# A change to a kernel

A Trainium2 kernel in raw Bass. Each change is traced through the code before it is run; then its result is given, and at the end why.

## The inputs

The reference program's inputs, by name, type and shape:

~~~text
x: float32 [8, 256, 512]
ctx_2048: float32 [8, 256, 512]
mask_1x1xSxS2_fc1: float32 [1, 1, 256, 256]
mask_Bx1xSxS2_ff1: float32 [8, 1, 256, 256]
L0_xattn_Wq: float32 [256, 256]
L0_xattn_Wk: float32 [256, 256]
L0_xattn_Wv: float32 [256, 256]
L0_xattn_Wo: float32 [256, 256]
L0_xattn_ln_q_g: float32 [256]
L0_xattn_ln_q_b: float32 [256]
L0_xattn_ln_kv_g: float32 [256]
L0_xattn_ln_kv_b: float32 [256]
L0_xattn_ffn_ln_g: float32 [256]
L0_xattn_ffn_ln_b: float32 [256]
L0_xattn_W1: float32 [256, 512]
L0_xattn_b1: float32 [512]
L0_xattn_W2: float32 [512, 256]
L0_xattn_b2: float32 [256]
L1_xattn_ln1_s: float32 [512]
L1_xattn_ln1_b: float32 [512]
L1_xattn_w_qkv: float32 [512, 1536]
L1_xattn_b_qkv: float32 [1536]
L1_xattn_w_ao: float32 [512, 512]
L1_xattn_b_ao: float32 [512]
L1_xattn_ln2_s: float32 [512]
L1_xattn_ln2_b: float32 [512]
L1_xattn_w_q: float32 [512, 512]
L1_xattn_b_q: float32 [512]
L1_xattn_w_kv: float32 [512, 1024]
L1_xattn_b_kv: float32 [1024]
L1_xattn_w_co: float32 [512, 512]
L1_xattn_b_co: float32 [512]
L1_xattn_ln3_s: float32 [512]
L1_xattn_ln3_b: float32 [512]
L1_xattn_w1: float32 [512, 2048]
L1_xattn_b1: float32 [2048]
L1_xattn_w2: float32 [2048, 512]
L1_xattn_b2: float32 [512]
~~~

## The kernel

This version passes the check below. Parts that the changes do not touch are left out, as marked.

~~~python
from contextlib import ExitStack
import concourse.bass as bass
from concourse import mybir
F32 = mybir.dt.float32
F32R = mybir.dt.float32r
BF16 = mybir.dt.bfloat16
ALU = mybir.AluOpType
ACT = mybir.ActivationFunctionType
AX_X = mybir.AxisListType.X
P = 128
BANK = 512
EPS = 1e-5
HEADS = 16
class Signal:
    def __init__(self, ctx, nc, name, per, unit=1):
        self.sem = ctx.enter_context(nc.semaphore(name))
        self.per = per
        self.unit = unit
    def at(self, b, n):
        return b * (self.per * self.unit) + n * self.unit
class Banks:
    def __init__(self, ctx, nc, name, n, read, **order):
        self.n = n
        self.tile = ctx.enter_context(nc.psum_tensor(name, [P, n, BANK], F32))
        self.read = read
        self.order = order
    def bank(self, section, use):
        return self.tile[:, self.order[section].index(use) % self.n, :]
    def claim(self, eng, section, use, b, late=False):
        at = self.order[section].index(use)
        if late and section == "steady":
            b = b + 1
        if at >= self.n:
            signal, n, is_late = self.read[self.order[section][at - self.n]]
            batch = b - 1 if is_late and section == "steady" else b
            eng.wait_ge(signal.sem, signal.at(batch, n))
        elif section != "first":
            k = at % self.n
            batch = b - 1 if section == "steady" else b
            if section == "steady":
                for i, u in list(enumerate(self.order["first"]))[::-1]:
                    if i % self.n == k:
                        signal, n, _ = self.read[u]
                        eng.wait_ge(signal.sem, signal.at(0, n))
                        break
            signal, n, is_late = [self.read[u] for i, u in enumerate(self.order["steady"]) if i % self.n == k][-1]
            eng.wait_ge(signal.sem, signal.at(batch, 0 if is_late else n))
        return self.bank(section, use)
def rowwise(v, tiles):
    return v.rearrange("(t p) -> p t", t=tiles)
def first_layer(nc, sems, x, ctx_in, pos, ident_in, W, hid, scratch_q, scratch_k, scratch_m):
    B, C, T = x.shape
    CT = C // P
    TT = T // P
    DH = C // HEADS
    F = W["W1"].shape[1]
    FT = F // P
    SCALE = float(DH) ** -0.5
    GROUP = P // 32
    NG = HEADS // GROUP
    RING = GROUP + 1
    Q_PARTS = (0, 0, 1, 1, 0, 2)
    K_PARTS = (0, 1, 0, 1, 2, 0)
    ROWS = len(Q_PARTS) * DH
    ROWS_M = ROWS + 3
    with ExitStack() as ctx:
        def sb(name, shape, dt=F32):
            return ctx.enter_context(nc.sbuf_tensor("a_" + name, shape, dt))
        def sig(name, per, unit=1):
            return Signal(sems, nc, "a_" + name, per, unit)
# ... lines 71 to 77 left out
        ident = sb("ident", [P, P])
# ... lines 79 to 107 left out
        def filled(name, per):
# ... lines 109 to 128 left out
        v_filled = sig("v_filled", 2)
# ... lines 130 to 154 left out
        front = [("tok", s, u) for s in range(2) for u in range(2)]
# ... lines 156 to 161 left out
        late = tail1 + tail2 + tail3
        read = {("m",): (m_rest, 1)}
# ... lines 164 to 172 left out
        read = {u: (*r, u in late) for u, r in read.items()}
        banks = Banks(ctx, nc, "a_d", 3, read, first=front + front2 + attn,
                      steady=front + tail1 + front2 + tail2 + tail3 + attn, last=late)
        score = ctx.enter_context(nc.psum_tensor("a_score", [P, 2, 2, BANK], F32))
        ctxp = ctx.enter_context(nc.psum_tensor("a_ctxp", [P, BANK], F32))
# ... lines 178 to 180 left out
        def _(sp):
            def load(dst, src, columns=False):
                sp.dma_start(dst, src, allow_slow_non_contiguous=columns).then_inc(weights_in.sem, 16)
            for s, src in enumerate((x, ctx_in)):
                sp.dma_start(xin[s][:], src[0].rearrange("(c p) t -> p c t", p=P)).then_inc(x_in[s].sem, 16)
# ... lines 186 to 194 left out
            def steps(b, fetch):
                if fetch:
                    for s, src in enumerate((x, ctx_in)):
                        sp.wait_ge(tok_filled[s].sem, tok_filled[s].at(b, 2))
                        sp.dma_start(xin[s][:], src[b + 1].rearrange("(c p) t -> p c t", p=P)).then_inc(x_in[s].sem, 16)
# ... lines 200 to 204 left out
                for s, (st, scr, order) in enumerate(((qst, scratch_q, Q_PARTS), (kst, scratch_k, K_PARTS))):
                    sp.wait_ge(parts_out[s].sem, parts_out[s].at(b, 3))
                    for c, part in enumerate(order):
                        sp.dma_start(st[c * DH:(c + 1) * DH, :, :],
                                     scr[b, part].rearrange("(h d) n -> d h n", d=DH)).then_inc(stacked.sem, 16)
# ... lines 210 to 229 left out
        def _(pool):
# ... lines 231 to 247 left out
            def front(b):
# ... lines 249 to 258 left out
        def _(pe_):
# ... lines 260 to 279 left out
            def front_b(sec, b):
                turn_to_channels(sec, b, 0, tokn[0])
                turn_to_channels(sec, b, 1, tokn[1])
                for s, (name, w, src) in enumerate((("q", wq, qnT), ("k", wk, kvnT))):
                    pe_.wait_ge(chan_done[s].sem, chan_done[s].at(b, CT))
                    for m in range(CT):
                        bank = banks.claim(pe_, sec, (name, m), b)
                        for k in range(CT):
                            mm = nc.tensor.matmul(bank, w[:, k, m * P:(m + 1) * P], src[:, k, :],
                                                  start=(k == 0), stop=(k == CT - 1))
                        mm.then_inc(qk_filled.sem, 1)
                for u in range(2):
                    bank = banks.claim(pe_, sec, ("v", u), b)
                    for t in range(2):
                        at = (2 * u + t) * P
                        for k in range(CT):
                            mm = nc.tensor.matmul(bank[:, t * C:(t + 1) * C], kvnT[:, k, at:at + P], wv[:, k, :],
                                                  start=(k == 0), stop=(k == CT - 1))
                    mm.then_inc(v_filled.sem, 1)
            def row_maxima(b, h):
                if h == 0:
                    pe_.wait_ge(stacked.sem, stacked.at(b, 2 * len(Q_PARTS)))
                for p in range(2):
# ... lines 303 to 306 left out
                    for j in range(2):
                        q = (2 * p + j) * P
                        mm = nc.tensor.matmul(score[:, p, j, :], qst[0:ROWS, h, q:q + P], kst[0:ROWS, h, :],
                                              start=True, stop=True)
                    mm.then_inc(score_filled.sem, 1)
# ... lines 312 to 317 left out
            def shifted_scores(b, h):
                if h == 0:
                    pe_.wait_ge(m_in.sem, m_in.at(b, 1))
                for p in range(2):
                    if h:
                        pe_.wait_ge(exp_done.sem, exp_done.at(b, 2 * h + p - 1))
                    for j in range(2):
                        k = (2 * p + j) * P
                        mm = nc.tensor.matmul(score[:, p, j, :], kst[0:ROWS_M, h, k:k + P], qst[0:ROWS_M, h, :],
                                              start=True, stop=True)
                    mm.then_inc(score_filled.sem, 1)
            def weigh_values(b, g):
# ... lines 330 to 333 left out
                for k in range(TT):
                    for j in range(GROUP):
                        h = GROUP * g + j
                        mm = nc.tensor.matmul(ctxp[32 * j:32 * j + 32, :], vaug[:, k, h, :], pt[:, h % RING, k, :],
                                              start=(k == 0), stop=(k == TT - 1), tile_position=(0, 32 * j))
                mm.then_inc(pv_done.sem, 1)
# ... lines 340 to 354 left out
            def tail_a(sec, b):
# ... lines 356 to 363 left out
                for m in range(CT):
                    bank = banks.claim(pe_, sec, ("y", m), b, late=True)
                    for k in range(CT):
                        mm = nc.tensor.matmul(bank, wo[:, k, m * P:(m + 1) * P], ctxT[:, k, :],
                                              start=(k == 0), stop=(k == CT - 1))
                    mm.then_inc(y_filled.sem, 1)
# ... lines 370 to 373 left out
            def tail_c(sec, b, m):
                if m < FT:
# ... lines 376 to 378 left out
                    for k in range(CT):
                        mm = nc.tensor.matmul(bank, w1[:, k, m * P:(m + 1) * P], hT[:, k, :],
                                              start=(k == 0), stop=(k == CT - 1))
                    mm.then_inc(f1_filled.sem, 1)
                else:
# ... lines 384 to 387 left out
                    for k in range(FT):
                        mm = nc.tensor.matmul(bank, w2[:, k, m * P:(m + 1) * P], gT[:, k, :],
                                              start=(k == 0), stop=(k == FT - 1))
                    mm.then_inc(f2_filled.sem, 1)
# ... lines 392 to 413 left out
        def _(act):
            def to_channels(sec, b, s, dst):
                for c in range(CT):
                    act.wait_ge(chan_filled[s].sem, chan_filled[s].at(b, c + 1))
                    nc.scalar.activation(dst[:, c, :], banks.bank(sec, ("chan", s, c)), ACT.Identity,
                                         bias=shifts[:, s, c:c + 1], scale=gains[:, s, c:c + 1]).then_inc(chan_done[s].sem, 1)
            def front_b(sec, b):
                act.wait_ge(r_done.sem, r_done.at(b, 0))
                to_channels(sec, b, 0, qnT)
                act.wait_ge(v_filled.sem, v_filled.at(b, 0))
# ... lines 424 to 433 left out
                for u in range(2):
                    act.wait_ge(v_filled.sem, v_filled.at(b, u + 1))
# ... lines 436 to 438 left out
            def attention(sec, b):
                act.wait_ge(m_filled.sem, m_filled.at(b, 1))
                act.wait_ge(m_out.sem, m_out.at(b, 0))
                nc.scalar.activation(mparts[:, 0, :], banks.bank(sec, ("m",))[0:HEADS, :], ACT.Copy,
                                     scale=-1.0).then_inc(m_high.sem, 1)
                for h in range(HEADS):
                    act.wait_ge(pv_done.sem, pv_done.at(b, 0 if h < RING else (h - RING) // GROUP + 1))
                    for p in range(2):
                        act.wait_ge(score_filled.sem, score_filled.at(b, 2 * HEADS + 2 * h + p + 1))
                        nc.scalar.activation(pt[:, h % RING, 2 * p:2 * p + 2, :], score[:, p, :, :], ACT.Exp,
                                             scale=SCALE).then_inc(exp_done.sem, 1)
# ... lines 450 to 457 left out
            def tail_c(sec, b):
                act.wait_ge(f2_filled.sem, f2_filled.at(b, 0))
                for m in range(FT):
                    act.wait_ge(f1_filled.sem, f1_filled.at(b, m + 1))
                    nc.scalar.activation(gT[:, m, :], banks.bank(sec, ("f1", m)), ACT.Gelu,
                                         bias=b1[:, m:m + 1]).then_inc(g_done.sem, 1)
# ... lines 464 to 477 left out
        def _(dve):
            def normalise(sec, b, s):
# ... lines 480 to 484 left out
                nc.vector.drain()
                for t in range(TT):
                    last = nc.vector.bn_aggr(mv[:, s, t, :], stats[:, s, t, :])
                nc.vector.drain()
# ... lines 489 to 517 left out
            def divide_context(sec, b, g):
                dve.wait_ge(ctx_filled.sem, ctx_filled.at(b, g + 1))
                bank = banks.bank(sec, ("ctx", g)).rearrange("p (t j c) -> p t j c", t=TT, c=32)
                nc.vector.reciprocal(rsum[:, g, :, :], bank[:, :, :, DH]).then_inc(ctx_sum.sem, 1)
# ... lines 522 to 561 left out
            nc.vector.memset(vaug[:, :, :, DH:DH + 1], 1.0).then_inc(consts.sem, 1)
# ... lines 563 to 568 left out
            with dve.Fori(0, B - 1) as i:
                front_a("steady", i + 1)
                tail_a("steady", i)
                front_b("steady", i + 1)
                tail_b("steady", i)
                for h in range(HEADS):
                    row_maximum(i + 1, h)
                    if h in (HEADS - 4, HEADS - 2):
                        tail_c("steady", i, (h - HEADS + 4) // 2)
                attention("steady", i + 1)
# ... lines 579 to 582 left out
def attention_layer(nc, sems, hid, enc_in, masks, ident_in, W, mid_out, scratch):
    B, S, D = hid.shape
    KT = D // P
    TT = S // P
    DH = D // HEADS
    SCALE = float(DH) ** -0.5
# ... lines 589 to 592 left out
    ROWS = len(Q_PARTS) * DH
    HH = HEADS // 2
    G = 4
    NU = HEADS // G * TT
    SELF, CROSS = 0, 1
    def unit(u):
        half, rest = divmod(u, NU // 2)
        tile, four = divmod(rest, HH // G)
        return half, tile, four
    with ExitStack() as ctx:
        def sb(name, shape, dt=F32):
            return ctx.enter_context(nc.sbuf_tensor("b_" + name, shape, dt))
        def sig(name, per, unit=1):
            return Signal(sems, nc, "b_" + name, per, unit)
        wqkv = sb("wqkv", [P, KT, 3 * D])
        wkv = sb("wkv", [P, KT, 2 * D])
        wq2 = sb("wq2", [P, KT, D])
        wout = [sb(f"wout{a}", [P, KT, D]) for a in range(2)]
# ... lines 611 to 614 left out
        bkv = sb("bkv", [P, 2 * KT])
        bqs = sb("bqs", [P, 2, KT])
        bout = [sb(f"bout{a}", [P, D]) for a in range(2)]
        ident = sb("ident", [P, P])
        half = sb("half", [P, 1])
        mask = [sb(f"mask{a}", [P, TT, S]) for a in range(2)]
        minus = [sb(f"minus{a}", [P, TT, S]) for a in range(2)]
        xt = sb("xt", [P, TT, D])
        x1 = sb("x1", [P, TT, D])
        xn = sb("xn", [P, TT, D])
        enc = sb("enc", [P, TT, D])
        lnT = sb("lnT", [P, KT, S])
        encT = sb("encT", [P, KT, S])
# ... lines 628 to 631 left out
        full = sb("full", [P, KT, S])
        parts = sb("parts", [P, 2, KT, S], F32R)
        qst = sb("qst", [ROWS, 2, HH, S], F32R)
        kst = sb("kst", [ROWS, 2, HH, S], F32R)
        val = [sb(f"val{a}", [P, TT, D]) for a in range(2)]
        t = sb("t", [P, 2, G, S])
        nmax = sb("nmax", [P, NU, G])
# ... lines 639 to 645 stand in the diff
        weights_in = sig("weights_in", 1, 16)
        x_in = sig("x_in", 1, 16)
        enc_load = sig("enc_load", 1, 16)
        mask_in = sig("mask_in", 1, 16)
# ... lines 650 to 658 left out
        enc_filled = sig("enc_filled", 2)
        enc_done = sig("enc_done", 2)
        q_filled = [sig(f"q_filled{a}", 2) for a in range(2)]
        k_filled = [sig(f"k_filled{a}", 2) for a in range(2)]
        v_filled = [sig(f"v_filled{a}", TT) for a in range(2)]
        q_full = [sig(f"q_full{a}", KT) for a in range(2)]
        k_full = [sig(f"k_full{a}", KT) for a in range(2)]
        v_done = [sig(f"v_done{a}", TT) for a in range(2)]
        q_parts = [sig(f"q_parts{a}", 1) for a in range(2)]
        k_parts = [sig(f"k_parts{a}", 1) for a in range(2)]
        q_out = [sig(f"q_out{a}", 2, 16) for a in range(2)]
        k_out = [sig(f"k_out{a}", 2, 16) for a in range(2)]
        stacked = [[sig(f"stacked{a}{h}", 2 * len(Q_PARTS), 16) for h in range(2)] for a in range(2)]
        score_filled = [sig(f"score_filled{a}", NU) for a in range(2)]
        masked = [sig(f"masked{a}", NU) for a in range(2)]
        max_done = [sig(f"max_done{a}", NU) for a in range(2)]
        exp_done = [sig(f"exp_done{a}", NU) for a in range(2)]
# ... lines 676 to 703 stand in the diff
            read |= {("q", a, u): (q_full[a], 2 * u + 2) for u in range(2)}
            read |= {("k", a, u): (k_full[a], 2 * u + 2) for u in range(2)}
            read |= {("v", a, t_): (v_done[a], t_ + 1) for t_ in range(TT)}
            read |= {("pt", a, u, k): (pt_done[a], u * TT + k + 1) for u in range(NU) for k in range(TT)}
# ... lines 708 to 714 stand in the diff
        @block.sync
        def _(sp):
            def load(dst, src, columns=False):
                sp.dma_start(dst, src, allow_slow_non_contiguous=columns).then_inc(weights_in.sem, 16)
# ... lines 719 to 721 left out
            load(ident[:], ident_in)
# ... lines 723 to 727 left out
            load(bkv[:], rowwise(W["b_kv"], 2 * KT), True)
            for dst, n in ((wqkv, "w_qkv"), (wkv, "w_kv"), (wq2, "w_q"), (wout[0], "w_ao"), (wout[1], "w_co")):
                load(dst[:], W[n].rearrange("(k p) n -> p k n", p=P))
            for a, n in enumerate(("b_ao", "b_co")):
                load(bout[a][:], W[n].rearrange("(a n) -> a n", a=1).broadcast_to([P, D]))
            load(mask[0][:], tokens(masks[0][0, 0]))
            sp.dma_start(enc[:], tokens(enc_in[0])).then_inc(enc_load.sem, 16)
            sp.dma_start(mask[1][:], tokens(masks[1][0, 0])).then_inc(mask_in.sem, 16)
            def put(a, b, which):
                ready, out = (q_parts, q_out) if which == 0 else (k_parts, k_out)
# ... lines 738 to 741 left out
            def stack(a, b, h, kinds=(0, 1), first=False):
                if a == SELF:
                    if not first:
                        sp.wait_ge(score_filled[CROSS].sem, score_filled[CROSS].at(b - 1, (h + 1) * NU // 2))
                else:
                    sp.wait_ge(score_filled[SELF].sem, score_filled[SELF].at(b, (h + 1) * NU // 2))
                for which, (out, st, order) in enumerate(((q_out, qst, Q_PARTS), (k_out, kst, K_PARTS))):
# ... lines 749 to 751 left out
                    for c, part in enumerate(order):
                        sp.dma_start(st[c * DH:(c + 1) * DH, h, :, :].bitcast(F32),
                                     scratch[a][which][b, part, h * HH * DH:(h + 1) * HH * DH, :].rearrange(
                                         "(h d) n -> d h n", d=DH)).then_inc(stacked[a][h].sem, 16)
            def front_puts(b):
                put(SELF, b, 0)
                put(SELF, b, 1)
            def late_steps(b, more):
                if more:
                    sp.wait_ge(x_done[0].sem, x_done[0].at(b, TT))
                    sp.dma_start(xt[:], tokens(hid[b + 1])).then_inc(x_in.sem, 16)
                put(CROSS, b, 1)
                if more:
                    sp.wait_ge(enc_filled.sem, enc_filled.at(b, 2))
                    sp.dma_start(enc[:], tokens(enc_in[b + 1])).then_inc(enc_load.sem, 16)
                stack(CROSS, b, 0, (1,))
                stack(CROSS, b, 1, (1,))
                put(CROSS, b, 0)
                stack(CROSS, b, 0, (0,))
                stack(CROSS, b, 1, (0,))
                if more:
                    front_puts(b + 1)
                    stack(SELF, b + 1, 0)
                    stack(SELF, b + 1, 1)
                    sp.wait_ge(max_done[CROSS].sem, max_done[CROSS].at(b, NU))
# ... lines 777 to 780 left out
            stack(SELF, 0, 0, first=True)
            stack(SELF, 0, 1, first=True)
# ... lines 783 to 787 left out
        def _(pool):
# ... lines 789 to 791 left out
            def rsqrt(b, a):
                pool.wait_ge(var_done[a].sem, var_done[a].at(b, 1))
                nc.gpsimd.tensor_tensor(rstd[:, a, :], vare[:, a, :], half[:].broadcast_to([P, TT]),
                                        ALU.pow).then_inc(rstd_done[a].sem, 1)
            def add_bias(b, a, x):
                pool.wait_ge(xn_done[a].sem, xn_done[a].at(b, 1))
                nc.gpsimd.tensor_tensor(x[:], x[:], bout[a][:].unsqueeze(1).broadcast_to([P, TT, D]),
# ... lines 799 to 803 left out
                add_bias(i, 1, x1)
                rsqrt(i + 1, 0)
                add_bias(i + 1, 0, xt)
            rsqrt(B - 1, 1)
# ... lines 808 to 815 stand in the diff
                            k = 2 * u + j
# ... lines 817 to 838 stand in the diff
            def front_project(sec, b):
# ... lines 840 to 852 stand in the diff
                if u % (NU // 2) == 0:
                    pe.wait_ge(stacked[a][h].sem, stacked[a][h].at(b, 2 * len(Q_PARTS)))
                if u >= 2:
                    pe.wait_ge(masked[a].sem, masked[a].at(b, u - 1))
                elif a == CROSS:
                    pe.wait_ge(masked[SELF].sem, masked[SELF].at(b, NU - 1 + u))
                elif not first:
                    pe.wait_ge(masked[CROSS].sem, masked[CROSS].at(b - 1, NU - 1 + u))
                for j in range(G):
                    hh = four * G + j
                    mm = nc.tensor.matmul(score[:, u % 2, j // 2, (j % 2) * S:(j % 2 + 1) * S],
# ... lines 864 to 870 stand in the diff
                        bank = banks.claim(pe, sec, ("pt", a, u, k), b, late=True)
                        for j in range(G):
                            last = nc.tensor.transpose(bank[:, j * P:(j + 1) * P], pr[:, u % 2, j, k * P:(k + 1) * P], ident[:])
                        last.then_inc(pt_filled[a].sem, 1)
                def weigh(u):
                    h, q, four = unit(u)
                    pe.wait_ge(pt_done[a].sem, pt_done[a].at(b, (u + 1) * TT))
                    if u == 0:
                        pe.wait_ge(v_done[a].sem, v_done[a].at(b, TT))
                    bank = banks.claim(pe, sec, ("w", a, u), b, late=True)
                    for k in range(TT):
                        for j in range(G):
                            head = (h * HH + four * G + j) * DH
# ... lines 884 to 891 stand in the diff
                        scores(b, a, u + 2)
# ... lines 893 to 898 stand in the diff
                by_token(sec, b, ("o", a), wout[a], 0, cxT, o_filled[a], True)
            def second(sec, b):
                pe.wait_ge(xn_done[1].sem, xn_done[1].at(b, 1))
                turn(sec, b, ("turn", 1), xn, turn_filled[1])
                pe.wait_ge(ln_done[1].sem, ln_done[1].at(b, KT))
                project(sec, b, ("q", 1), wq2, 0, lnT, q_filled[1], True)
            pe.wait_ge(weights_in.sem, 16 * WEIGHTS)
            front_turn("first", 0)
            front_project("first", 0)
            front_values("first", 0)
# ... lines 909 to 915 stand in the diff
                if more:
                    front_turn(sec, b + 1)
                    front_project(sec, b + 1)
# ... lines 919 to 929 stand in the diff
            late_steps("last", B - 1, False)
        @block.scalar
        def _(act):
            def turned(sec, b, a):
                for k in range(KT):
                    act.wait_ge(turn_filled[a].sem, turn_filled[a].at(b, k // 2 + 1))
# ... lines 936 to 943 stand in the diff
                                         bias=bias[:, k:k + 1], scale=scale).then_inc(done[a].sem, 1)
            def front(sec, b, first):
                if not first:
                    act.wait_ge(q_filled[1].sem, q_filled[1].at(b - 1, 2))
                turned(sec, b, 0)
                if not first:
                    act.wait_ge(q_parts[1].sem, q_parts[1].at(b - 1, 1))
# ... lines 951 to 968 stand in the diff
                    act.wait_ge(pt_filled[a].sem, pt_filled[a].at(b, (u - 1) * TT))
                elif a == CROSS:
                    act.wait_ge(pt_filled[SELF].sem, pt_filled[SELF].at(b, (NU - 1 + u) * TT))
                elif not first:
                    act.wait_ge(pt_filled[CROSS].sem, pt_filled[CROSS].at(b - 1, (NU - 1 + u) * TT))
                for j in range(G):
# ... lines 975 to 981 stand in the diff
                        if k == 0:
                            if u >= 2:
                                act.wait_ge(pv_done[a].sem, pv_done[a].at(b, u - 1))
                        nc.scalar.activation(pt[:, u % 2, k, :], banks.bank(sec, ("pt", a, u, k)), ACT.Copy).then_inc(pt_done[a].sem, 1)
                exponentials(b, a, 1)
                for u in range(NU):
# ... lines 988 to 993 stand in the diff
                    act.wait_ge(cx_done[a].sem, cx_done[a].at(b, k // 2 * (NU // 2) + NU // 2 - 1 + k % 2))
                    nc.scalar.activation(cxT[:, k, :], cxT[:, k, :], ACT.Identity, bias=bias[:, k:k + 1]).then_inc(cxT_done[a].sem, 1)
            def second(sec, b):
                turned(sec, b, 1)
                act.wait_ge(k_parts[1].sem, k_parts[1].at(b, 1))
                biased(sec, b, "q", 1, q_filled, q_full, bqs[:, 1, :], SCALE)
            act.wait_ge(weights_in.sem, 16 * WEIGHTS)
            act.wait_ge(set_up.sem, 2)
            front("first", 0, True)
# ... lines 1003 to 1020 stand in the diff
            late_steps("last", B - 1, False)
        @block.vector
        def _(dve):
            def normalise(b, a, x):
                for t_ in range(TT):
                    nc.vector.bn_stats(stats[:, a, t_, :], x[:, t_, :])
                nc.vector.drain()
                for t_ in range(TT):
                    last = nc.vector.bn_aggr(mv[:, a, t_, :], stats[:, a, t_, :])
                nc.vector.drain()
                nc.vector.tensor_scalar(vare[:, a, :], mv[:, a, :, 1], EPS, None, ALU.add).then_inc(var_done[a].sem, 1)
            def apply(b, a, x):
                dve.wait_ge(rstd_done[a].sem, rstd_done[a].at(b, 1))
                for t_ in range(TT):
                    last = nc.vector.tensor_scalar(xn[:, t_, :], x[:, t_, :], mv[:, a, t_, 0:1], rstd[:, a, t_:t_ + 1],
                                                   ALU.subtract, ALU.mult)
                last.then_inc(xn_done[a].sem, 1)
            def split(b, full_done, ready, out, out_count):
                dve.wait_ge(full_done.sem, full_done.at(b, KT))
                if out is not None:
                    dve.wait_ge(out.sem, out_count)
                nc.vector.tensor_copy(parts[:, 0], full[:])
                nc.vector.drain()
                nc.vector.tensor_tensor(parts[:, 1], full[:], parts[:, 0].bitcast(F32), ALU.subtract).then_inc(ready.sem, 1)
# ... lines 1045 to 1051 left out
            def front_split(b, first):
                if first:
                    split(b, q_full[0], q_parts[0], None, 0)
                else:
                    split(b, q_full[0], q_parts[0], q_out[1], q_out[1].at(b - 1, 2))
                split(b, k_full[0], k_parts[0], q_out[0], q_out[0].at(b, 2))
            def negative(b):
                nc.vector.tensor_scalar(minus[1][:], mask[1][:], 1.0, MASKED, ALU.subtract, ALU.mult).then_inc(minus_done.sem, 1)
            def soften(b, a, u, first=False):
# ... lines 1061 to 1064 left out
                elif a == CROSS:
                    dve.wait_ge(exp_done[SELF].sem, exp_done[SELF].at(b, NU - 1 + u))
                elif not first:
                    dve.wait_ge(exp_done[CROSS].sem, exp_done[CROSS].at(b - 1, NU - 1 + u))
                nc.vector.tensor_tensor(t[:, u % 2], score[:, u % 2].rearrange("p x (y n) -> p (x y) n", y=2),
                                        mask[a][:, q, :].unsqueeze(1).broadcast_to([P, G, S]), ALU.mult).then_inc(masked[a].sem, 1)
                nc.vector.drain()
                for j in range(G):
                    last = nc.vector.tensor_tensor_reduce(t[:, u % 2, j, :], t[:, u % 2, j, :], minus[a][:, q, :], -1.0, HUGE,
                                                          ALU.add, ALU.min, accum_out=nmax[:, u, j:j + 1])
                last.then_inc(max_done[a].sem, 1)
# ... lines 1076 to 1084 stand in the diff
                    if u == 0 and a == CROSS:
                        dve.wait_ge(o_filled[SELF].sem, o_filled[SELF].at(b, TT))
                    bank = banks.bank(sec, ("w", a, u))
                    nc.vector.tensor_copy(spread[:, u % 2, :], bank[:, P:2 * P])
                    nc.vector.drain()
                    nc.vector.tensor_tensor(cxT[:, 2 * h + four, q * P:(q + 1) * P], bank[:, 0:P], spread[:, u % 2, :],
                                            ALU.mult).then_inc(cx_done[a].sem, 1)
                invert(0)
                for u in range(2, NU):
# ... lines 1094 to 1099 stand in the diff
            def output(sec, b, a):
                dve.wait_ge(x_biased[a].sem, x_biased[a].at(b, 1))
                if a == SELF:
                    dve.wait_ge(x_out.sem, x_out.at(b, 0))
                x = xt if a == SELF else x1
                for t_ in range(TT):
                    dve.wait_ge(o_filled[a].sem, o_filled[a].at(b, t_ + 1))
                    nc.vector.tensor_tensor(x1[:, t_, :], banks.bank(sec, ("o", a, t_)), x[:, t_, :], ALU.add).then_inc(x_done[a].sem, 1)
# ... lines 1108 to 1118 left out
            front_split(0, True)
            soften(0, SELF, 0, first=True)
            soften(0, SELF, 1, first=True)
            def late_steps(sec, b, more):
# ... lines 1123 to 1129 stand in the diff
                    front_norm(b + 1)
                split(b, q_full[1], q_parts[1], k_out[1], k_out[1].at(b, 2))
                if more:
                    front_apply(b + 1, False)
                    front_split(b + 1, False)
                dve.wait_ge(minus_done.sem, minus_done.at(b, 1))
                soften(b, CROSS, 0)
                soften(b, CROSS, 1)
                attend(sec, b, CROSS)
                if more:
                    soften(b + 1, SELF, 0)
                    soften(b + 1, SELF, 1)
                output(sec, b, CROSS)
            with dve.Fori(0, B - 1) as i:
                late_steps("steady", i, True)
            late_steps("last", B - 1, False)
def network_layer(nc, sems, mid_in, ident_in, W, out):
    B, S, D = mid_in.shape
    KT = D // P
    TT = S // P
    F = W["w1"].shape[1]
    FT = F // P
    with ExitStack() as ctx:
        def sb(name, shape, dt=F32):
            return ctx.enter_context(nc.sbuf_tensor("c_" + name, shape, dt))
        def sig(name, per, unit=1):
            return Signal(sems, nc, "c_" + name, per, unit)
        w1 = sb("w1", [P, KT, F])
        w2 = sb("w2", [P, FT, D])
# ... lines 1159 to 1161 left out
        b2 = sb("b2", [P, D])
        ident = sb("ident", [P, P])
        half = sb("half", [P, 1])
        xt = sb("xt", [P, TT, D])
        xn = sb("xn", [P, TT, D])
        xb = sb("xb", [P, TT, D])
# ... lines 1168 to 1171 left out
        lnT = sb("lnT", [P, KT, S])
        gT = sb("gT", [P, FT, S])
        res = sb("res", [P, TT, D])
# ... lines 1175 to 1189 left out
        turns = [("turn", u) for u in range(2)]
        ups = [("f1", u) for u in range(FT // 2)]
        downs = [("f2", t_) for t_ in range(TT)]
        read = {("turn", u): (ln_done, 2 * u + 2, False) for u in range(2)}
        read |= {("f1", u): (g_done, 2 * u + 2, True) for u in range(FT // 2)}
        read |= {("f2", t_): (res_done, t_ + 1, True) for t_ in range(TT)}
        banks = Banks(ctx, nc, "c_d", 6, read, first=turns, steady=ups + turns + downs, last=ups + downs)
# ... lines 1197 to 1200 left out
        def _(sp):
            def load(dst, src, columns=False):
                sp.dma_start(dst, src, allow_slow_non_contiguous=columns).then_inc(weights_in.sem, 16)
# ... lines 1204 to 1221 left out
        def _(pool):
# ... lines 1223 to 1225 left out
            with pool.Fori(0, B) as b:
                pool.wait_ge(var_done.sem, var_done.at(b, 1))
                nc.gpsimd.tensor_tensor(rstd[:], vare[:], half[:].broadcast_to([P, TT]), ALU.pow).then_inc(rstd_done.sem, 1)
                pool.wait_ge(xn_done.sem, xn_done.at(b, 1))
                pool.wait_ge(res_done.sem, res_done.at(b, 0))
                nc.gpsimd.tensor_tensor(xb[:], xt[:], b2[:].unsqueeze(1).broadcast_to([P, TT, D]), ALU.add).then_inc(xb_done.sem, 1)
        @block.tensor
        def _(pe):
            def turn(sec, b):
                pe.wait_ge(xn_done.sem, xn_done.at(b, 1))
                for u in range(2):
                    bank = banks.claim(pe, sec, ("turn", u), b)
                    for j in range(2):
                        for t_ in range(TT):
                            k = 2 * u + j
                            last = nc.tensor.transpose(bank[:, (j * TT + t_) * P:(j * TT + t_ + 1) * P],
                                                       xn[:, t_, k * P:(k + 1) * P], ident[:])
                    last.then_inc(turn_filled.sem, 1)
            def up(sec, b):
                pe.wait_ge(ln_done.sem, ln_done.at(b, KT))
                for u in range(FT // 2):
                    bank = banks.claim(pe, sec, ("f1", u), b, late=True)
                    for j in range(2):
                        m = (2 * u + j) * P
                        for k in range(KT):
                            mm = nc.tensor.matmul(bank[:, j * S:(j + 1) * S], w1[:, k, m:m + P], lnT[:, k, :],
                                                  start=(k == 0), stop=(k == KT - 1))
                    mm.then_inc(f1_filled.sem, 1)
            def down(sec, b):
                pe.wait_ge(g_done.sem, g_done.at(b, FT))
                for t_ in range(TT):
                    bank = banks.claim(pe, sec, ("f2", t_), b, late=True)
                    for k in range(FT):
                        mm = nc.tensor.matmul(bank, gT[:, k, t_ * P:(t_ + 1) * P], w2[:, k, :],
                                              start=(k == 0), stop=(k == FT - 1))
                    mm.then_inc(f2_filled.sem, 1)
# ... lines 1262 to 1271 left out
        def _(act):
            def turned(sec, b):
                act.wait_ge(f1_filled.sem, f1_filled.at(b, 0))
                for k in range(KT):
                    act.wait_ge(turn_filled.sem, turn_filled.at(b, k // 2 + 1))
                    nc.scalar.activation(lnT[:, k, :], banks.bank(sec, ("turn", k // 2))[:, (k % 2) * S:(k % 2 + 1) * S],
                                         ACT.Identity, bias=shift[:, k:k + 1], scale=gain[:, k:k + 1]).then_inc(ln_done.sem, 1)
            def gelu(sec, b):
                act.wait_ge(f2_filled.sem, f2_filled.at(b, 0))
                for m in range(FT):
                    act.wait_ge(f1_filled.sem, f1_filled.at(b, m // 2 + 1))
                    nc.scalar.activation(gT[:, m, :], banks.bank(sec, ("f1", m // 2))[:, (m % 2) * S:(m % 2 + 1) * S],
                                         ACT.Gelu_apprx_tanh, bias=b1[:, m:m + 1]).then_inc(g_done.sem, 1)
# ... lines 1285 to 1291 left out
        def _(dve):
            def normalise(b):
# ... lines 1294 to 1296 left out
                nc.vector.drain()
                for t_ in range(TT):
                    last = nc.vector.bn_aggr(mv[:, t_, :], stats[:, t_, :])
                nc.vector.drain()
# ... lines 1301 to 1307 left out
            def add(sec, b):
                dve.wait_ge(xb_done.sem, xb_done.at(b, 1))
                dve.wait_ge(x_out.sem, x_out.at(b, 0))
                for t_ in range(TT):
                    dve.wait_ge(f2_filled.sem, f2_filled.at(b, t_ + 1))
                    nc.vector.tensor_tensor(res[:, t_, :], banks.bank(sec, ("f2", t_)), xb[:, t_, :], ALU.add).then_inc(res_done.sem, 1)
# ... lines 1314 to 1323 left out
def build(nc, a, out):
    x = a["x"]
    B, C, T = x.shape
# ... lines 1327 to 1367 left out
~~~

## The check

Each version is built for the chip and then run in the instruction-level simulator with its race detector on. The run must end, and the outputs must be finite and agree with the reference within bounds. A version can fail by a data race, a semaphore race, a deadlock, NaN or inf, wrong values, a read of memory that it has not written, or a refusal by the build. The simulator fills memory that was never written with NaN and refuses most reads of bytes that still belong to an earlier tile.

## Change 1, to the kernel above

~~~diff
--- before.py
+++ after.py
@@ -639,7 +639,6 @@
         pr = sb("pr", [P, 2, G, S])
         esum = sb("esum", [P, NU, G])
         inverse = sb("inverse", [P, NU, G])
-        wide = sb("wide", [P, 2, G, DH])
         spread = sb("spread", [P, 2, P])
         pt = sb("pt", [P, 2, TT, G * P])
         cxT = sb("cxT", [P, KT, S])
@@ -676,28 +675,31 @@
         pt_filled = [sig(f"pt_filled{a}", NU * TT) for a in range(2)]
         pt_done = [sig(f"pt_done{a}", NU * TT) for a in range(2)]
         pv_done = [sig(f"pv_done{a}", NU) for a in range(2)]
-        wide_done = [sig(f"wide_done{a}", NU) for a in range(2)]
+        inverse_done = [sig(f"inverse_done{a}", NU) for a in range(2)]
         cx_done = [sig(f"cx_done{a}", NU) for a in range(2)]
         cxT_done = [sig(f"cxT_done{a}", KT) for a in range(2)]
         o_filled = [sig(f"o_filled{a}", TT) for a in range(2)]
         x_done = [sig(f"x_done{a}", TT) for a in range(2)]
         x_out = sig("x_out", 1, 16)
         front = [("turn", 0, u) for u in range(2)] + [("q", 0, u) for u in range(2)]
-        front += [("k", 0, u) for u in range(2)] + [("v", 0, t_) for t_ in range(TT)]
-        encode = [("enc", u) for u in range(2)]
-        encode += [("k", 1, u) for u in range(2)] + [("v", 1, t_) for t_ in range(TT)]
-        def attend_uses(a):
+        front += [("k", 0, u) for u in range(2)]
+        front_values = [("v", 0, t_) for t_ in range(TT)]
+        encode = [("v", 1, t_) for t_ in range(TT)]
+        def attend_uses(a, fill):
             uses = []
             for u in range(NU):
                 uses += [("pt", a, u, k) for k in range(TT)] + ([("w", a, u - 1)] if u else [])
+                uses += [f for f, at in fill.items() if at == u]
             return uses + [("w", a, NU - 1)]
+        SELF_FILL = {("enc", 0): 0, ("enc", 1): 1, ("k", 1, 0): 2, ("k", 1, 1): 4}
+        CROSS_FILL = {("v", 0, 0): 1, ("v", 0, 1): 3}
         def output_uses(a):
             return [("o", a, t_) for t_ in range(TT)]
         second = [("turn", 1, u) for u in range(2)] + [("q", 1, u) for u in range(2)]
-        before = attend_uses(0) + output_uses(0) + encode + second
-        late = before + attend_uses(1) + output_uses(1)
+        before = attend_uses(0, SELF_FILL) + output_uses(0) + encode + second
+        late = before + attend_uses(1, {}) + output_uses(1)
         order_last = late
-        order_steady = before + front + attend_uses(1) + output_uses(1)
+        order_steady = before + front + attend_uses(1, CROSS_FILL) + output_uses(1)
         read = {("enc", u): (enc_done, u + 1) for u in range(2)}
         for a in range(2):
             read |= {("turn", a, u): (ln_done[a], 2 * u + 2) for u in range(2)}
@@ -708,7 +710,7 @@
             read |= {("w", a, u): (cx_done[a], u + 1) for u in range(NU)}
             read |= {("o", a, t_): (x_done[a], t_ + 1) for t_ in range(TT)}
         read = {u: (*r, u in late) for u, r in read.items()}
-        banks = Banks(ctx, nc, "b_d", 4, read, first=front, steady=order_steady, last=order_last)
+        banks = Banks(ctx, nc, "b_d", 4, read, first=front + front_values, steady=order_steady, last=order_last)
         score = ctx.enter_context(nc.psum_tensor("b_score", [P, 2, 2, BANK], F32))
         WEIGHTS = 16
         block = ctx.enter_context(nc.Block())
@@ -808,8 +810,8 @@
             add_bias(B - 1, 1, x1)
         @block.tensor
         def _(pe):
-            def turn(sec, b, use, src, filled):
-                for u in range(2):
+            def turn(sec, b, use, src, filled, us=range(2)):
+                for u in us:
                     bank = banks.claim(pe, sec, use + (u,), b, late=use != ("turn", 0))
                     for j in range(2):
                         for t_ in range(TT):
@@ -817,22 +819,25 @@
                             last = nc.tensor.transpose(bank[:, (j * TT + t_) * P:(j * TT + t_ + 1) * P],
                                                        src[:, t_, k * P:(k + 1) * P], ident[:])
                     last.then_inc(filled.sem, 1)
-            def project(sec, b, use, w, col, src, filled, is_late):
-                for u in range(2):
-                    bank = banks.claim(pe, sec, use + (u,), b, late=is_late)
-                    for j in range(2):
-                        m = col + (2 * u + j) * P
-                        for k in range(KT):
-                            mm = nc.tensor.matmul(bank[:, j * S:(j + 1) * S], w[:, k, m:m + P], src[:, k, :],
-                                                  start=(k == 0), stop=(k == KT - 1))
-                    mm.then_inc(filled.sem, 1)
-            def by_token(sec, b, use, w, col, src, filled, is_late):
-                for t_ in range(TT):
-                    bank = banks.claim(pe, sec, use + (t_,), b, late=is_late)
+            def project(sec, b, use, w, col, src, filled, is_late, steps=range(4)):
+                for n in steps:
+                    u, j = divmod(n, 2)
+                    bank = banks.claim(pe, sec, use + (u,), b, late=is_late) if j == 0 else banks.bank(sec, use + (u,))
+                    m = col + n * P
                     for k in range(KT):
+                        mm = nc.tensor.matmul(bank[:, j * S:(j + 1) * S], w[:, k, m:m + P], src[:, k, :],
+                                              start=(k == 0), stop=(k == KT - 1))
+                    if j == 1:
+                        mm.then_inc(filled.sem, 1)
+            def by_token(sec, b, use, w, col, src, filled, is_late, steps=range(2 * TT)):
+                for n in steps:
+                    t_, j = divmod(n, 2)
+                    bank = banks.claim(pe, sec, use + (t_,), b, late=is_late) if j == 0 else banks.bank(sec, use + (t_,))
+                    for k in range(j * KT // 2, (j + 1) * KT // 2):
                         mm = nc.tensor.matmul(bank, src[:, k, t_ * P:(t_ + 1) * P], w[:, k, col:col + D],
                                               start=(k == 0), stop=(k == KT - 1))
-                    mm.then_inc(filled.sem, 1)
+                    if j == 1:
+                        mm.then_inc(filled.sem, 1)
             def front_turn(sec, b):
                 pe.wait_ge(xn_done[0].sem, xn_done[0].at(b, 1))
                 turn(sec, b, ("turn", 0), xn, turn_filled[0])
@@ -840,13 +845,21 @@
                 pe.wait_ge(ln_done[0].sem, ln_done[0].at(b, KT))
                 project(sec, b, ("q", 0), wqkv, 0, lnT, q_filled[0], False)
                 project(sec, b, ("k", 0), wqkv, D, lnT, k_filled[0], False)
-            def front_values(sec, b):
-                by_token(sec, b, ("v", 0), wqkv, 2 * D, lnT, v_filled[0], False)
+            def front_values(sec, b, steps=range(2 * TT)):
+                by_token(sec, b, ("v", 0), wqkv, 2 * D, lnT, v_filled[0], False, steps)
+            def self_fill(sec, b, u):
+                if u < 2:
+                    if u == 0:
+                        pe.wait_ge(enc_load.sem, enc_load.at(b, 1))
+                    turn(sec, b, ("enc",), enc, enc_filled, (u,))
+                elif u < 6:
+                    if u == 2:
+                        pe.wait_ge(enc_done.sem, enc_done.at(b, 2))
+                    project(sec, b, ("k", 1), wkv, 0, encT, k_filled[1], True, (u - 2,))
+            def cross_fill(sec, b, u):
+                if 1 <= u < 5:
+                    front_values(sec, b, (u - 1,))
             def encode(sec, b):
-                pe.wait_ge(enc_load.sem, enc_load.at(b, 1))
-                turn(sec, b, ("enc",), enc, enc_filled)
-                pe.wait_ge(enc_done.sem, enc_done.at(b, 2))
-                project(sec, b, ("k", 1), wkv, 0, encT, k_filled[1], True)
                 by_token(sec, b, ("v", 1), wkv, D, encT, v_filled[1], True)
             def scores(b, a, u, first=False):
                 h, q, four = unit(u)
@@ -864,7 +877,7 @@
                                           qst[:, h, hh, q * P:(q + 1) * P], kst[:, h, hh, :],
                                           start=True, stop=True)
                 mm.then_inc(score_filled[a].sem, 1)
-            def attend(sec, b, a):
+            def attend(sec, b, a, fill=None, fill_b=None):
                 def turn_probs(u):
                     pe.wait_ge(exp_done[a].sem, exp_done[a].at(b, u + 1))
                     for k in range(TT):
@@ -884,8 +897,8 @@
                             nc.tensor.matmul(bank[j * DH:(j + 1) * DH, 0:P], val[a][:, k, head:head + DH],
                                              pt[:, u % 2, k, j * P:(j + 1) * P],
                                              start=(k == 0), stop=(k == TT - 1), tile_position=(0, j * DH))
-                    pe.wait_ge(wide_done[a].sem, wide_done[a].at(b, u + 1))
-                    mm = nc.tensor.transpose(bank[:, P:2 * P], wide[:, u % 2].rearrange("p a b -> p (a b)"), ident[:])
+                    pe.wait_ge(inverse_done[a].sem, inverse_done[a].at(b, u + 1))
+                    mm = nc.tensor.transpose(bank[:, P:2 * P], inverse[:, u, :].unsqueeze(2).broadcast_to([P, G, DH]), ident[:])
                     mm.then_inc(pv_done[a].sem, 1)
                 for u in range(NU):
                     if u + 2 < NU:
@@ -893,6 +906,8 @@
                     turn_probs(u)
                     if u:
                         weigh(u - 1)
+                    if fill:
+                        fill(sec, fill_b, u)
                 weigh(NU - 1)
             def output(sec, b, a):
                 pe.wait_ge(cxT_done[a].sem, cxT_done[a].at(b, KT))
@@ -909,7 +924,7 @@
             scores(0, SELF, 0, first=True)
             scores(0, SELF, 1, first=True)
             def late_steps(sec, b, more):
-                attend(sec, b, SELF)
+                attend(sec, b, SELF, self_fill, b)
                 output(sec, b, SELF)
                 encode(sec, b)
                 second(sec, b)
@@ -919,11 +934,11 @@
                 scores(b, CROSS, 0)
                 scores(b, CROSS, 1)
                 if more:
-                    front_values(sec, b + 1)
-                attend(sec, b, CROSS)
-                if more:
+                    attend(sec, b, CROSS, cross_fill, b + 1)
                     scores(b + 1, SELF, 0)
                     scores(b + 1, SELF, 1)
+                else:
+                    attend(sec, b, CROSS)
                 output(sec, b, CROSS)
             with pe.Fori(0, B - 1) as i:
                 late_steps("steady", i, True)
@@ -936,8 +951,8 @@
                     bank = banks.bank(sec, ("turn", a, k // 2))
                     nc.scalar.activation(lnT[:, k, :], bank[:, (k % 2) * S:(k % 2 + 1) * S], ACT.Identity,
                                          bias=shifts[:, a, k:k + 1], scale=gains[:, a, k:k + 1]).then_inc(ln_done[a].sem, 1)
-            def biased(sec, b, use, a, filled, done, bias, scale):
-                for k in range(KT):
+            def biased(sec, b, use, a, filled, done, bias, scale, tiles=range(KT)):
+                for k in tiles:
                     act.wait_ge(filled[a].sem, filled[a].at(b, k // 2 + 1))
                     bank = banks.bank(sec, (use, a, k // 2))
                     nc.scalar.activation(full[:, k, :], bank[:, (k % 2) * S:(k % 2 + 1) * S], ACT.Identity,
@@ -951,18 +966,22 @@
                 biased(sec, b, "q", 0, q_filled, q_full, bqs[:, 0, :], SCALE)
                 act.wait_ge(q_parts[0].sem, q_parts[0].at(b, 1))
                 biased(sec, b, "k", 0, k_filled, k_full, bqkv[:, KT:2 * KT], 1.0)
-            def values(sec, b, a):
-                for t_ in range(TT):
+            def values(sec, b, a, tiles=range(TT)):
+                for t_ in tiles:
                     act.wait_ge(v_filled[a].sem, v_filled[a].at(b, t_ + 1))
                     nc.scalar.activation(val[a][:, t_, :], banks.bank(sec, ("v", a, t_)), ACT.Copy).then_inc(v_done[a].sem, 1)
-            def encode(sec, b):
-                for u in range(2):
+            def self_fill(sec, b, u):
+                if u < 2:
                     act.wait_ge(enc_filled.sem, enc_filled.at(b, u + 1))
                     nc.scalar.activation(encT[:, 2 * u:2 * u + 2, :], banks.bank(sec, ("enc", u)).rearrange("p (k n) -> p k n", k=2),
                                          ACT.Copy).then_inc(enc_done.sem, 1)
-                act.wait_ge(k_parts[0].sem, k_parts[0].at(b, 1))
-                biased(sec, b, "k", 1, k_filled, k_full, bkv[:, 0:KT], 1.0)
-                values(sec, b, 1)
+                elif u in (3, 5):
+                    if u == 3:
+                        act.wait_ge(k_parts[0].sem, k_parts[0].at(b, 1))
+                    biased(sec, b, "k", 1, k_filled, k_full, bkv[:, 0:KT], 1.0, (u - 3, u - 2))
+            def cross_fill(sec, b, u):
+                if u in (2, 4):
+                    values(sec, b, 0, (u // 2 - 1,))
             def exponentials(b, a, u, first=False):
                 act.wait_ge(max_done[a].sem, max_done[a].at(b, u + 1))
                 if u >= 2:
@@ -975,7 +994,7 @@
                     last = nc.scalar.activation(pr[:, u % 2, j, :], t[:, u % 2, j, :], ACT.Exp, scale=-1.0,
                                                 bias=nmax[:, u, j:j + 1], accum_out=esum[:, u, j:j + 1])
                 last.then_inc(exp_done[a].sem, 1)
-            def attend(sec, b, a):
+            def attend(sec, b, a, fill=None, fill_b=None):
                 def keep(u):
                     for k in range(TT):
                         act.wait_ge(pt_filled[a].sem, pt_filled[a].at(b, u * TT + k + 1))
@@ -988,6 +1007,8 @@
                     keep(u)
                     if u + 2 < NU:
                         exponentials(b, a, u + 2)
+                    if fill:
+                        fill(sec, fill_b, u)
             def output(sec, b, a):
                 bias = bqkv[:, 2 * KT:3 * KT] if a == SELF else bkv[:, KT:2 * KT]
                 for k in range(KT):
@@ -1003,18 +1024,18 @@
             values("first", 0, 0)
             exponentials(0, SELF, 0, first=True)
             def late_steps(sec, b, more):
-                attend(sec, b, SELF)
+                attend(sec, b, SELF, self_fill, b)
                 output(sec, b, SELF)
-                encode(sec, b)
+                values(sec, b, 1)
                 second(sec, b)
                 if more:
                     front(sec, b + 1, False)
                 exponentials(b, CROSS, 0)
                 if more:
-                    values(sec, b + 1, 0)
-                attend(sec, b, CROSS)
-                if more:
+                    attend(sec, b, CROSS, cross_fill, b + 1)
                     exponentials(b + 1, SELF, 0)
+                else:
+                    attend(sec, b, CROSS)
                 output(sec, b, CROSS)
             with act.Fori(0, B - 1) as i:
                 late_steps("steady", i, True)
@@ -1076,9 +1097,7 @@
             def attend(sec, b, a):
                 def invert(u):
                     dve.wait_ge(exp_done[a].sem, exp_done[a].at(b, u + 1))
-                    nc.vector.reciprocal(inverse[:, u, :], esum[:, u, :])
-                    nc.vector.drain()
-                    nc.vector.tensor_copy(wide[:, u % 2], inverse[:, u, :].unsqueeze(2).broadcast_to([P, G, DH])).then_inc(wide_done[a].sem, 1)
+                    nc.vector.reciprocal(inverse[:, u, :], esum[:, u, :]).then_inc(inverse_done[a].sem, 1)
                 def divide(u):
                     h, q, four = unit(u)
                     dve.wait_ge(pv_done[a].sem, pv_done[a].at(b, u + 1))
@@ -1094,6 +1113,8 @@
                     soften(b, a, u)
                     divide(u - 2)
                     invert(u - 1)
+                if a == SELF:
+                    split(b, k_full[1], k_parts[1], k_out[0], k_out[0].at(b, 2))
                 divide(NU - 2)
                 invert(NU - 1)
                 divide(NU - 1)
@@ -1123,7 +1144,6 @@
                 attend(sec, b, SELF)
                 output(sec, b, SELF)
                 second_norm(b)
-                split(b, k_full[1], k_parts[1], k_out[0], k_out[0].at(b, 2))
                 dve.wait_ge(mask_in.sem, mask_in.at(b, 1))
                 negative(b)
                 if more:
~~~

### Trace

1. The diff, in order.
- `wide` is dropped. `wide_done` becomes `inverse_done`.
- `front` loses its v uses. `encode` keeps only ("v",1,t). `attend_uses` takes fills: enc 0/1 at u=0/1, k1 at u=2/4, v0 at u=1/3. The bank orders follow.
- `turn`, `project` and `by_token` gain step arguments, and `by_token` cuts one K sum in two halves.
- PE fills are added. The transpose reads `inverse` by broadcast.
- ACT: `biased` and `values` take tile lists, and fills follow each `attend` trip.
- DVE: `invert` is one instruction, and the k1 split moves into `attend(SELF)` before `divide(NU - 2)`.

2. Sizes. `bank` holds 512 fp32 and `by_token` fills it with D columns. KT=4, TT=2, S=256, DH=32, G=4 and NU=8 fit the printed shapes: `project` writes two S-wide halves, and `bank[j * DH:...]` covers 128 rows. PSUM is 4 banks for b_d and 4 for score, 8 in all, unchanged. SBUF shrinks.

3. Does the PE issue in the declared order? A PE trip does `turn_probs(u)`, `weigh(u - 1)`, fill. `attend_uses` lists pt, w(u-1), fill. Steady SELF: pt00 0, pt01 1, enc0 2, pt10 3, pt11 4, w0 5, enc1 6, pt2 7-8, w1 9, k10 10, pt3 11-12, w2 13, pt4 14-15, w3 16, k11 17, pt5 18-19, w4 20, pt6 21-22, w5 23, pt7 24-25, w6 26, w7 27. Then o 28-29, v1 30-31, turn1 32-33, q1 34-35, front 36-41. Cross: pt0 42-43, pt1 44-45, w0 46, v00 47, pt2 48-49, w1 50, pt3 51-52, w2 53, v01 54, pt4 55-56, w3 57, pt5 58-59, ending with o 68-69. The order matches.

4. Does the wrap of 70 uses, not a multiple of 4, break reuse? `claim` for at<4 takes the last steady use with `i % self.n == k`: 68, 69, 66, 67, all late, hence `at(i, 0)`, the whole previous batch. On the first trip it also waits for first's uses 4..7 (k0 and v0), at (0,n). `last` starts from the same four. Reuse is covered.

5. Batch numbers for the moved v0. `attend(sec, b, CROSS, cross_fill, b + 1)` gives `front_values` b=i+1, not late. Claim 54 looks at w1 (50), late, batch b-1=i. Claim 51 (pt30, late, b becomes i+1) looks at v00, not late, so `v_done[0].at(i+1, 1)`. Both name the right batch.

6. Can a claim deadlock on a half-filled bank? k10 is claimed at u=2 and completed at u=3; the next user of its bank is 14, at u=4. ACT at u=3 runs `keep(3)`, `exponentials(5)`, then reads k10. `exponentials(5)` needs soften(5), which follows divide(2), which needs weigh(2), issued at PE u=3. PE's u=3 claims look at 7, 8 and 9, already served. k11 (17) completes at u=5 and blocks 21 at u=6. ACT's u=5 fill follows `exponentials(7)`, needing soften(7), which follows divide(4); weigh(4) is at PE u=5. No cycle.

7. The early fills. enc1 (6) waits for enc0 via `enc_done` 1, which ACT gives at u=0 after `exponentials(2)`. That needs soften(2), after invert(0), with scores(2) issued at PE u=0. k10 (10) needs `enc_done` 2 from ACT u=1, after `exponentials(3)`; soften(3) follows divide(0), and weigh(0) is PE u=1. It closes.

8. Cross fills. v00 is completed at u=2, read by ACT at u=2 and needed by 51 at u=3. v01 is completed at u=4, read at ACT u=4 after `exponentials(6)`; soften(6) follows divide(3), and weigh(3) is PE u=4. Claim 58 at u=5 then proceeds.

9. Does splitting the sum lose data? n=0 runs k=0,1 with start at k=0, n=1 runs k=2,3 with stop at 3. Between them come pt transposes and w matmuls in other banks. The Trainium skill's PSUM page says start clears written bits only in the bank and quadrants written, so the open v bank (47, bank 3) keeps its bits against 48-50 (banks 0, 1, 2). For v01 (54, bank 2), 55-57 use banks 3, 0, 1. `project` halves are complete groups in separate columns. The sum holds.

10. The moved split. It waits `k_full[1]` at KT, given at ACT u=5, and `k_out[0].at(b, 2)`, which the SELF stacks already needed. It stands after divide(5), invert(6), so weigh(6)'s `inverse_done` 7 is already given. Claim 27 needs cx_done 6, given before the split. ACT writes `full` for k1 only after `k_parts[0]`. The next split waits `k_out[1]`, and SP's earlier `x_done[0]` wait depends on `output`, which needs nothing later. No cycle and no overwrite.

11. Buffers living longer. `lnT` for b+1 is read by v0 inside CROSS; it is overwritten by `turned(…, 1)` of b+1 only after `turn_filled[1]`, a later PE instruction. The tensor page states matmuls complete in program order. `encT` is rewritten after `enc_filled` of the next batch, behind the old v1 matmuls. `enc` is reloaded after `enc_filled` at 2. `val[0]` is rewritten after `v_filled[0]` of b+1, behind SELF's weighing. All close.

12. `inverse` now feeds PE directly. Its write increments `inverse_done`, on which PE waits. It is shared by both attends, but DVE rewrites slot u only after `divide` waited `pv_done` to 8, incremented by that very transpose. The removed drain: does a `spread` slot lose its order? divide(5) reads slot 1, divide(7) writes it, and divide(6)'s drain lies between. `esum` slots are rewritten by ACT after `max_done` of a later soften, which has a drain.

13. Is the broadcast operand legal? `[P, G, DH]` with inner step 0 is an SBUF fp32 read from partition dim 0, with 4*32=128 elements, the identity's width. The SBUF page allows later dims as element steps along the partition. Row 32j+d of the result is the inverse of head j, the former `wide` layout. Whether the builder's transpose takes three dims is the remaining doubt; nothing printed refuses it.

14. The `last` section uses the same SELF fills, b=B-1, and no cross fill; its order has none, and `claim` uses batch b. It is consistent.

15. No printed line yields a fault. The riskiest access is the direct `inverse` read, closed for ordering by `inverse_done` and `pv_done`; builder acceptance of its shape is the residual risk. The forecast is that the check passes.

Verdict before the run: it passes the check (chance of passing: 82 in 100).

### Result

The version was refused by the build.

~~~text
AssertionError: matmul: the stationary operand (lhsT) lowers to [[32, 128], [1, 4], [0, 32]], which must be a [K, M] pattern with exactly one free dimension (got 3 dims including the partition dim); slice or rearrange lhsT so its free dims merge (the compiler back end: "RHS AP can only have one free dimension")
  line 944, in _: late_steps("steady", i, True)
  line 927, in late_steps: attend(sec, b, SELF, self_fill, b)
  line 908, in attend: weigh(u - 1)
  line 901, in weigh: mm = nc.tensor.transpose(bank[:, P:2 * P], inverse[:, u, :].unsqueeze(2).broadcast_to([P, G, DH]), ident[:])
~~~

## Trying a fix

The build refuses the stationary operand of the transpose in `weigh`: [[32, 128], [1, 4], [0, 32]]. The 32 is the row of `inverse`, NU * G = 8 * 4 elements; [1, 4] walks the G heads and [0, 32] repeats each DH times. A step of 1 over four and a step of 0 over 32 cannot merge, so two free dimensions remain where one is allowed. The old `wide` was dense and merged to 128. The changed transpose line is the fault; step 13 only left it in doubt. A repair that keeps `wide` out must put head j's inverse on rows 32j to 32j+31 of columns P to 2P. One identity matmul per head does so: its stationary operand has only [0, 32]. Swapping the operands would not transpose. No other printed stationary operand has this shape.

~~~diff
--- before.py
+++ after.py
@@ -899,5 +899,7 @@
                                              start=(k == 0), stop=(k == TT - 1), tile_position=(0, j * DH))
                     pe.wait_ge(inverse_done[a].sem, inverse_done[a].at(b, u + 1))
-                    mm = nc.tensor.transpose(bank[:, P:2 * P], inverse[:, u, :].unsqueeze(2).broadcast_to([P, G, DH]), ident[:])
+                    for j in range(G):
+                        mm = nc.tensor.matmul(bank[j * DH:(j + 1) * DH, P:2 * P], inverse[:, u, j:j + 1].broadcast_to([P, DH]), ident[:],
+                                              start=True, stop=True, tile_position=(0, j * DH))
                     mm.then_inc(pv_done[a].sem, 1)
                 for u in range(NU):
~~~

Each stationary operand is now [[32, 128], [0, 32]], one free dimension, and the output and tile position match the value matmuls above. Each start clears bits in its own quadrant only after the value sums there are complete. `pv_done` stays on the last matmul, so its count is unchanged. The remaining risks are a refusal of step 0 in a stationary operand and a fault in the fills that the build error hid; the traced waits make both unlikely. Chance of passing: 83 in 100.

The patched version passed the check.

The pass confirms that the build accepts a zero-step stationary operand and that the outputs stay within bounds; the patched version was not run on a chip. The traced waits that the try named bear on the fills alone; they say nothing about whether a step of 0 is accepted. The patch cures the fault for the check and adds no wait. It keeps `wide` and its copy out, and gives up the single transpose for G = 4 identity matmuls per unit. The fills and the moved split passed only together with it.

## Why change 1 failed

The rule comes from the message: outside DoubleRow, a matmul's stationary operand must lower to exactly one free dimension, once its free dims have merged. The Trainium skill's TensorE page gives a transpose as `in.T @ identity` and a matmul as `lhsT.T @ rhs`, so the data to be transposed falls under that rule. Before the change, `rearrange("p a b -> p (a b)")` on a buffer of real copies satisfied it.

On a chip. The build refuses this version, so no program exists and nothing reaches a chip.

The trace in hindsight. Step 13 went wrong. It quoted the right operand, counted "4*32=128 elements", and ended "nothing printed refuses it". It checked the partition dimension and the element total, named the doubt whether the builder takes the extra dimension, and set against it only the absence of a rule. Step 15 then kept the doubt only as "residual risk", and its sentence "No printed line yields a fault" is false: the printed transpose line is the one refused.

The printed code gave a warning: the removed line flattened `wide` before the transpose, and other stationary slices, such as `w[:, k, m:m + P]` and `val[a][:, k, head:head + DH]`, have one free dimension. Writing out steps 1 and 0 would have shown that the broadcast cannot be flattened likewise.

The order positions in step 3, the wrap in step 4 and the banks in step 9 recount correctly. The orderings in the other steps have no bearing on the refusal; the patched version, which keeps those lines except the transpose in `weigh`, passed the check with them.

To carry over. When a change gives a TensorE transpose's input or an `lhsT` a new view, such as a broadcast in place of a materialised buffer, write out the [step, count] pairs and check that the free dimensions merge into one; a matching element count is not enough.
